# A change to a kernel

A Trainium2 kernel in Tile. Each change is traced through the code before it is run; then its result is given, and at the end why.

## The inputs

From the reference program:

~~~python
kernel_name = 'mk_gps_d1_gnn_r16_01db31'
~~~

The reference program's inputs, by name, type and shape:

~~~text
x: float32 [3125, 256]
src: int32 [53125]
dst: int32 [53125]
edge_weight: float32 [53125]
L0_gnn_W: float32 [256, 256]
L0_gnn_b: float32 [256]
L0_mix_Wq: float32 [256, 256]
L0_mix_Wk: float32 [256, 256]
L0_mix_Wv: float32 [256, 256]
L0_mix_Wm: float32 [256, 256]
L0_mix_W1: float32 [512, 512]
L0_mix_W2: float32 [512, 256]
L0_mix_g1: float32 [256]
L0_mix_b1: float32 [256]
L0_mix_g2: float32 [256]
L0_mix_b2: float32 [256]
L0_ffn_gate_w: float32 [256, 16]
L0_ffn_gate_b: float32 [16]
L0_ffn_w1: float32 [16, 256, 512]
L0_ffn_w2: float32 [16, 256, 512]
L0_ffn_w3: float32 [16, 512, 256]
~~~

## The kernel

This version passes the check below. Parts that the changes do not touch are left out, as marked.

~~~python
from contextlib import ExitStack, nullcontext
import concourse.bass as bass
import concourse.tile as tile
from concourse import mybir
from concourse._compat import with_exitstack
from concourse.masks import make_identity
F32 = mybir.dt.float32
BF16 = mybir.dt.bfloat16
I32 = mybir.dt.int32
AF = mybir.ActivationFunctionType
ALU = mybir.AluOpType
AX = mybir.AxisListType
PSUM = bass.MemoryType.PSUM
DRAM = bass.MemoryType.DRAM
N = 3125
C = 256
E = 53125
P = 128
V = 125
NT = N // V
H = 8
D = C // H
NE = 16
F = 512
BS = 256
LANES = 128
NB = (2 * N + NE * (BS - 1)) // BS
NL = NB * BS // LANES
SURE = 32
EJ = E // V
GN = 5
NG = N // GN
GC = NG // V
WIN = 128
PARTS = ((0, 8), (8, 16), (16, NT))
RND = 12582912.0
ATT_EPS = 1e-6
LN_EPS = 1e-5
GROUP = 4
@with_exitstack
def tile_gps_layer(ctx: ExitStack, tc: tile.TileContext, a: dict, out: bass.AP):
    nc = tc.nc
    const = ctx.enter_context(tc.tile_pool(name="const", bufs=1))
    small = ctx.enter_context(tc.tile_pool(name="small", bufs=4))
    dram = ctx.enter_context(tc.tile_pool(name="dram", bufs=1, space=DRAM))
    xn_d = dram.tile([NT * P, C], F32, name="xn_d")
    y_d = dram.tile([NT * P, C], F32, name="y_d")
    first_d = dram.tile([NG, 1], I32, name="first_d")
    adj_d = [dram.tile([P, 25, t1 - t0, P], F32, name=f"adj_d{i}") for i, (t0, t1) in enumerate(PARTS)]
    def row_bcast(src, n, name):
        t = const.tile([P, n], F32, name=name)
        nc.scalar.dma_start(t, bass.AP(tensor=src.tensor, offset=src.offset, ap=[[0, P], [1, n]]))
        return t
    def rsqrt(var, n):
        v = small.tile([P, NT], F32, name="rs_v")[:, :n]
        hv = small.tile([P, NT], F32, name="rs_h")[:, :n]
        bits = small.tile([P, NT], I32, name="rs_b")[:, :n]
        y = small.tile([P, NT], F32, name="rs_y")[:, :n]
        s = small.tile([P, NT], F32, name="rs_s")[:, :n]
        nc.vector.tensor_scalar(v, var, LN_EPS, None, op0=ALU.add)
        nc.vector.tensor_scalar(hv, v, -0.5, None, op0=ALU.mult)
        nc.vector.tensor_scalar(bits, v.bitcast(I32), 1, None, op0=ALU.logical_shift_right)
        nc.vector.tensor_scalar(y.bitcast(I32), bits, -1.0, float(0x5F3759DF), op0=ALU.mult, op1=ALU.add)
        for _ in range(3):
            nc.vector.tensor_tensor(s, y, y, op=ALU.mult)
            nc.vector.tensor_tensor(s, s, hv, op=ALU.mult)
            nc.vector.scalar_tensor_tensor(y, s, 1.5, y, op0=ALU.add, op1=ALU.mult)
        return y
    def stats(mv, src):
        st = small.tile([P, 6], F32, name="bn_st")
        nc.vector.bn_stats(st, src)
        nc.vector.bn_aggr(mv, st)
    def rounded(to, src, by, shift):
        nc.vector.tensor_scalar(to, src, 1.0 / by, -shift / by, op0=ALU.mult, op1=ALU.add)
        nc.vector.tensor_scalar(to, to, RND, RND, op0=ALU.add, op1=ALU.subtract)
    def placed(node, pool, shape, name):
        hi = pool.tile(shape, F32, name=f"{name}_a")
        rounded(hi, node, 125.0, 62.0)
        r = pool.tile(shape, F32, name=f"{name}_r")
        nc.vector.scalar_tensor_tensor(r, hi, -125.0, node, op0=ALU.mult, op1=ALU.add)
        t = pool.tile(shape, F32, name=f"{name}_t")
        rounded(t, r, 5.0, 2.0)
        nc.vector.scalar_tensor_tensor(r, t, -5.0, r, op0=ALU.mult, op1=ALU.add)
        row = pool.tile(shape, F32, name=f"{name}_p")
        nc.vector.scalar_tensor_tensor(row, r, 25.0, hi, op0=ALU.mult, op1=ALU.add)
        return t, r, row
    ident = const.tile([128, 128], F32, name="ident")
    make_identity(nc, ident)
    x_all = const.tile([P, NT, C], F32, name="x_all")
    iota_p = const.tile([128, P], F32, name="iota_p")
    nc.gpsimd.iota(iota_p, pattern=[[1, P]], base=0, channel_multiplier=0, allow_small_or_imprecise_dtypes=True)
    ones = const.tile([P, P], F32, name="ones")
    nc.gpsimd.memset(ones, 1.0)
    before = const.tile([V, V], F32, name="before")
    nc.gpsimd.affine_select(out=before, in_=ones[:V, :V], pattern=[[1, V]], compare_op=ALU.is_gt, fill=0.0,
                            base=0, channel_multiplier=-1)
    key_q = const.tile([128, GC, V], F32, name="key_q")
    key_l = const.tile([128, GC, V], F32, name="key_l")
    key_w = const.tile([128, GC, V], F32, name="key_w")
    loops = const.tile([1, 1], I32, name="loops")
    logits = const.tile([P, NT, NE], F32, name="logits")
    mv_g = const.tile([P, NT, 2], F32, name="mv_g")
    from_i = const.tile([LANES, NL], I32, name="from_i")
    to_i = const.tile([LANES, NL], I32, name="to_i")
    share = const.tile([LANES, NL], F32, name="share")
    eid = const.tile([1, NB], I32, name="eid")
    n_blk = const.tile([1, 1], I32, name="n_blk")
# ... lines 108 to 110 left out
    w_first = first.enter_context(tc.tile_pool(name="w_first", bufs=1))
    dst_sb = w_first.tile([V, EJ], I32, name="dst_sb")
# ... lines 113 to 115 left out
    wcat = w_first.tile([128, 2, 3 * C], F32, name="wcat")
    for i, name in enumerate(("gnn_WT", "Wk", "Wv")):
        nc.scalar.dma_start(wcat[:, :, i * C : (i + 1) * C], a[name].rearrange("(k p) o -> p k o", p=128))
    wq = w_first.tile([128, 2, C], F32, name="wq")
    nc.scalar.dma_start(wq, a["Wq"].rearrange("(k p) o -> p k o", p=128))
    wm = w_first.tile([128, 2, C], F32, name="wm")
    nc.scalar.dma_start(wm, a["Wm"].rearrange("(k p) o -> p k o", p=128))
    w1 = w_first.tile([128, 4, F], F32, name="w1")
    nc.scalar.dma_start(w1, a["W1"].rearrange("(k p) o -> p k o", p=128))
    w2 = w_first.tile([128, 4, C], F32, name="w2")
    nc.scalar.dma_start(w2, a["W2"].rearrange("(k p) o -> p k o", p=128))
    g1 = const.tile([128, 2], F32, name="g1")
    nc.scalar.dma_start(g1, a["g1"])
    b1 = const.tile([128, 2], F32, name="b1")
# ... lines 130 to 134 left out
    gate_w = const.tile([128, 2, NE], F32, name="gate_w")
    nc.scalar.dma_start(gate_w, a["gate_w"].rearrange("(k p) e -> p k e", p=128))
    cb = const.tile([P, C], F32, name="cb")
    nc.vector.tensor_tensor(cb, b2, gnn_b, op=ALU.add)
    xnT = w_first.tile([128, 2, NT * P], F32, name="xnT")
    y_all = w_first.tile([P, NT, C], F32, name="y_all")
    kvz = w_first.tile([128, 2, 132], F32, name="kvz")
    work = first.enter_context(tc.tile_pool(name="work", bufs=3))
    ps = ExitStack()
    adj_ps = ps.enter_context(tc.tile_pool(name="adj_ps", bufs=2, space=PSUM))
    a_ps = ps.enter_context(tc.tile_pool(name="a_ps", bufs=2, space=PSUM))
    kv = ExitStack()
    kv_ps = kv.enter_context(tc.tile_pool(name="kv_ps", bufs=1, space=PSUM))
    with tc.tile_pool(name="prep", bufs=1) as prep:
        thr = prep.tile([V, GC], F32, name="thr")
        nc.gpsimd.iota(thr, pattern=[[GN * V, GC]], base=0, channel_multiplier=GN,
                       allow_small_or_imprecise_dtypes=True)
        heads = prep.tile([V, V], F32, name="heads")
        d0 = prep.tile([V, 1], F32, name="d0")
        nc.vector.tensor_copy(d0, dst_sb[:, 0:1])
        nc.vector.tensor_scalar(heads, ident[:V, :V], d0, None, op0=ALU.mult)
        ph = adj_ps.tile([128, 4, P], F32, name="pa")[:V, 0, :V]
        nc.tensor.matmul(ph, lhsT=ones[:V, :V], rhs=heads, start=True, stop=True)
        cmp_h = prep.tile([V, GC, V], F32, name="cmp_h")
        row_f = prep.tile([V, GC], F32, name="row_f")
        shape = [V, GC, V]
# ... lines 161 to 164 left out
        row_i = prep.tile([V, GC], I32, name="row_i")
        nc.vector.tensor_copy(row_i, row_f)
        rows = prep.tile([V, GC, EJ], I32, name="rows")
# ... lines 168 to 171 left out
        cmp_r = prep.tile([V, GC, EJ], BF16, name="cmp_r")
        start_f = prep.tile([V, GC], F32, name="start_f")
        shape = [V, GC, EJ]
        nc.vector.tensor_tensor(cmp_r, rows, thr[:, :, None].to_broadcast(shape), op=ALU.is_lt)
        nc.vector.tensor_reduce(start_f, cmp_r, AX.X, ALU.add)
        nc.vector.scalar_tensor_tensor(start_f, row_f, float(EJ), start_f, op0=ALU.mult, op1=ALU.add)
        nc.vector.tensor_scalar(start_f, start_f, float(E - WIN), None, op0=ALU.min)
        start_i = prep.tile([V, GC], I32, name="start_i")
        nc.vector.tensor_copy(start_i, start_f)
        nc.sync.dma_start(first_d.rearrange("(i r) o -> r (i o)", r=V), start_i)
        win = prep.tile([V, GC, WIN, 3], I32, name="win")
# ... lines 183 to 186 left out
        shape = [V, GC, WIN]
        src_f = prep.tile(shape, F32, name="src_f")
        nc.vector.tensor_copy(src_f, win[:, :, :, 0])
        tile_s, _, row_s = placed(src_f, prep, shape, "src")
        dd = prep.tile(shape, F32, name="dd")
        nc.vector.tensor_tensor(dd, win[:, :, :, 1], thr[:, :, None].to_broadcast(shape), op=ALU.subtract)
        ok = prep.tile(shape, F32, name="ok")
        nc.vector.tensor_scalar(ok, dd, 0.0, None, op0=ALU.is_ge)
        nc.vector.scalar_tensor_tensor(ok, dd, float(GN - 1), ok, op0=ALU.is_le, op1=ALU.mult)
        key = prep.tile(shape, F32, name="key")
        nc.vector.scalar_tensor_tensor(key, tile_s, float(GN), dd, op0=ALU.mult, op1=ALU.add)
        nc.vector.scalar_tensor_tensor(key, key, 1.0, ok, op0=ALU.add, op1=ALU.mult)
        nc.vector.tensor_scalar(key, key, -1.0, None, op0=ALU.add)
        taken = prep.tile([V, 1], F32, name="taken")
        nc.vector.tensor_reduce(taken, ok.rearrange("p i e -> p (i e)"), AX.X, ALU.add)
        wgt = prep.tile(shape, F32, name="wgt")
        nc.vector.tensor_copy(wgt, win.bitcast(F32)[:, :, :, 2])
        for name, of, to in (("q", key, key_q), ("l", row_s, key_l), ("w", wgt, key_w)):
            for i0, n in ((0, 4), (4, 1)):
                pk = adj_ps.tile([128, 4, P], F32, name="pa")[:, :, :V]
# ... lines 207 to 209 left out
        pt = adj_ps.tile([128, 4, P], F32, name="pa")[0:1, 0, 0:1]
        nc.tensor.matmul(pt, lhsT=taken, rhs=ones[:V, 0:1], start=True, stop=True)
        missed = prep.tile([1, 1], F32, name="missed")
        nc.vector.tensor_scalar(missed, pt, float(E), float(EJ), op0=ALU.is_lt, op1=ALU.mult)
        nc.vector.tensor_copy(loops, missed)
    nbr = first.enter_context(tc.tile_pool(name="nbr", bufs=3))
    half = ExitStack()
    hot = half.enter_context(tc.tile_pool(name="hot", bufs=3))
    def adjacency(part, at, to):
        q, lo, w = (at(k.rearrange("p i r -> p (i r)")) for k in (key_q, key_l, key_w))
        n = q.shape[1]
        shape = [128, n, P]
        of = iota_p[:, None, :].to_broadcast(shape)
        hq = hot.tile([128, 4, P], F32, name="hq")
        nc.vector.tensor_tensor(hq[:, :n, :], of, q[:, :, None].to_broadcast(shape), op=ALU.is_equal)
        hl = hot.tile([128, 4, P], F32, name="hl")
        nc.vector.tensor_tensor(hl[:, :n, :], of, lo[:, :, None].to_broadcast(shape), op=ALU.is_equal)
        hw = hot.tile([128, 4, P], F32, name="hw")
        nc.gpsimd.tensor_tensor(hw[:, :n, :], hq[:, :n, :], w[:, :, None].to_broadcast(shape), op=ALU.mult)
        pa = adj_ps.tile([128, 4, P], F32, name="pa")
        for j in range(n):
            nc.tensor.matmul(pa[:, j, :], lhsT=hw[:, j, :], rhs=hl[:, j, :], start=True, stop=True)
        rows = hot.tile([128, 4, P], F32, name="adj")
# ... lines 233 to 235 left out
    for part, (t0, t1) in enumerate(PARTS):
# ... lines 237 to 245 left out
    def adjacencies(n):
        for _ in range(min(n, len(todo))):
            adjacency(*todo.pop(0))
    pkv = kv_ps.tile([128, 2, 129], F32, name="pkv")
    mv = w_first.tile([P, NT, 2], F32, name="mv")
    for t in range(NT):
# ... lines 252 to 257 left out
        xn = work.tile([P, C], F32, name="xn")
# ... lines 259 to 261 left out
        ptr = a_ps.tile([128, 2, P], F32, name="tok", bufs=3)
# ... lines 263 to 265 left out
        pyk = a_ps.tile([P, 2 * C], F32, name="big")
        pv = a_ps.tile([P, C], F32, name="tok", bufs=3)
# ... lines 268 to 273 left out
        v_sb = work.tile([P, 2, 129], F32, name="v_sb")
        nc.vector.memset(v_sb[:, :, 128:129], 1.0)
        nc.scalar.activation(v_sb[:, :, :128], pv.rearrange("p (c v) -> p c v", c=2), AF.Copy, scale=1.0 / N)
        ek = work.tile([P, C], F32, name="ek")
        nc.vector.tensor_scalar(ek, pyk[:, C:], 0.0, None, op0=ALU.min)
        nc.scalar.activation(ek, ek, AF.Exp)
        k_sb = work.tile([P, C], F32, name="k_sb")
# ... lines 281 to 284 left out
        nc.gpsimd.tensor_tensor(xn, xn, cb, op=ALU.add)
# ... lines 286 to 293 left out
    sel = loop.enter_context(tc.tile_pool(name="sel", bufs=1))
    at_f = const.tile([V, 1], F32, name="at_f")
    nc.gpsimd.iota(at_f, pattern=[[0, 1]], base=0, channel_multiplier=1, allow_small_or_imprecise_dtypes=True)
    n_loops = nc.values_load(loops[0:1, 0:1], min_val=0, max_val=EJ)
    with tc.For_i(0, n_loops, 1) as it:
        r = sel.tile([V, 3], I32, name="r")
        nc.sync.dma_start(r, a["edges"][bass.ds(it * V, V), :])
        dst_f = sel.tile([V, 1], F32, name="l_dst")
        nc.vector.tensor_copy(dst_f, r[:, 1:2])
        grp = sel.tile([V, 1], F32, name="l_grp")
        rounded(grp, dst_f, 5.0, 2.0)
        grp_i = sel.tile([V, 1], I32, name="l_grp_i")
        nc.vector.tensor_copy(grp_i, grp)
        at_i = sel.tile([V, 1], I32, name="l_at")
        nc.gpsimd.indirect_dma_start(out=at_i, out_offset=None, in_=first_d[:, :],
                                     in_offset=bass.IndirectOffsetOnAxis(ap=grp_i[:, 0:1], axis=0))
        past = sel.tile([V, 1], F32, name="l_past")
        nc.vector.tensor_tensor(past, at_f, at_i, op=ALU.subtract)
        nc.vector.tensor_scalar(at_f, at_f, float(V), None, op0=ALU.add)
        took = sel.tile([V, 1], F32, name="l_took")
        nc.vector.tensor_scalar(took, past, 0.0, None, op0=ALU.is_ge)
        nc.vector.scalar_tensor_tensor(took, past, float(WIN), took, op0=ALU.is_lt, op1=ALU.mult)
# ... lines 316 to 318 left out
        nc.vector.scalar_tensor_tensor(t_d, t_d, float(P), p_d, op0=ALU.mult, op1=ALU.add)
        row_d = sel.tile([V, 1], I32, name="l_row")
        nc.vector.tensor_copy(row_d, t_d)
        g = sel.tile([V, C], F32, name="l_g")
        nc.gpsimd.indirect_dma_start(out=g, out_offset=None, in_=y_d[:, :],
                                     in_offset=bass.IndirectOffsetOnAxis(ap=row_d[:, 0:1], axis=0))
        src1 = sel.tile([V, 1], F32, name="l_src")
# ... lines 326 to 328 left out
        for t in range(NT):
            one = sel.tile([V, P], F32, name="l_one")
            nc.vector.tensor_scalar(one, iota_p[:V, :], p_s, took, op0=ALU.is_equal, op1=ALU.mult)
            pg = a_ps.tile([P, C], F32, name="tok", bufs=3)
# ... lines 333 to 337 left out
    b_ps = ps.enter_context(tc.tile_pool(name="b_ps", bufs=1, space=PSUM))
    mix = half.enter_context(tc.tile_pool(name="mix", bufs=2))
    def neighbours(part, t):
        t0, t1 = PARTS[part]
        size = 125 * (t1 - t0) * P
        rows = nbr.tile([P, NT - PARTS[-1][0], P], F32, name="nbr")[:, : t1 - t0, :]
        flat = adj_d[part].rearrange("q a t l -> (q a t l)")[t * size : t * size + P * (t1 - t0) * P]
        nc.sync.dma_start(rows, flat.rearrange("(p t l) -> p t l", p=P, l=P))
        return rows
    def messages(part, t, n):
        t0, t1 = PARTS[part]
        pb = b_ps.tile([P, 2, C], F32, name="pb")
        for i in range(n):
            rows = neighbours(part, t + i)
            for k in range(t0, t1):
                nc.tensor.matmul(pb[:, i, :], lhsT=rows[:, k - t0, :], rhs=y_all[:, k, :],
                                 start=(k == t0 and i == 0), stop=(k == t1 - 1), skip_group_check=True)
        nc.vector.tensor_tensor(x_all[:, t : t + n, :], x_all[:, t : t + n, :], pb[:, :n, :], op=ALU.add)
    early = [(part, t, min(2, NT - t)) for part in range(len(PARTS) - 1) for t in range(0, NT, 2)]
    def mixer(t0, nt):
        w = nt * P
        c0 = t0 * P
        qT = mix.tile([128, 2, GROUP * P], F32, name="qT")
        for c in range(2):
            pq = a_ps.tile([128, 512], F32, name="big")
# ... lines 363 to 365 left out
            eq = mix.tile([128, GROUP * P], F32, name="eq")
# ... lines 367 to 369 left out
        mv = small.tile([P, GROUP, 2], F32, name="mv_m")
        mw = mix.tile([P, GROUP, C], F32, name="mw")
        for i in range(nt):
            cols = slice(i * P, (i + 1) * P)
            pm = a_ps.tile([P, 2, 132], F32, name="tok", bufs=3)
            for c in range(2):
                nc.tensor.matmul(pm[:, c, :], lhsT=qT[:, c, cols], rhs=kvz[:, c, :], start=True, stop=True)
            z = small.tile([P, H], F32, name="z")
# ... lines 378 to 380 left out
            msg = work.tile([P, C], F32, name="msg")
# ... lines 382 to 388 left out
            ptr = a_ps.tile([128, 2, P], F32, name="tok", bufs=3)
            for k in range(2):
                nc.tensor.transpose(ptr[:, k, :], msg[:, k * 128 : (k + 1) * 128], ident)
            msgT = work.tile([128, 2, P], F32, name="msgT")
            nc.scalar.copy(msgT, ptr)
            pw = a_ps.tile([P, C], F32, name="tok", bufs=3)
# ... lines 395 to 399 left out
        mT = mix.tile([128, 2, GROUP * P], F32, name="mT", bufs=1)
        for i in range(nt):
            nc.vector.tensor_scalar(mw[:, i, :], mw[:, i, :], mv[:, i, 0:1], rstd[:, i : i + 1],
                                    op0=ALU.subtract, op1=ALU.mult)
            ptr = a_ps.tile([128, 2, P], F32, name="tok", bufs=3)
# ... lines 405 to 409 left out
        hT = mix.tile([128, 4, GROUP * P], F32, name="hT", bufs=1)
        for j in range(4):
            ph = a_ps.tile([128, 512], F32, name="big")
# ... lines 413 to 417 left out
        mv2 = small.tile([P, GROUP, 2], F32, name="mv_m2")
        hw = mix.tile([P, GROUP, C], F32, name="mw")
        for i in range(nt):
            po = a_ps.tile([P, C], F32, name="tok", bufs=3)
# ... lines 422 to 442 left out
    dense = ExitStack()
    d_ps = dense.enter_context(tc.tile_pool(name="d_ps", bufs=3, space=PSUM))
    g_ps = dense.enter_context(tc.tile_pool(name="g_ps", bufs=2, space=PSUM))
    def last_messages(t):
        part = len(PARTS) - 1
        t0, t1 = PARTS[part]
        rows = neighbours(part, t)
        pg = d_ps.tile([P, C], F32, name="pg")
        for k in range(t0, t1):
            nc.tensor.matmul(pg, lhsT=rows[:, k - t0, :], rhs=y_all[:, k, :], start=(k == t0), stop=(k == t1 - 1))
        nc.vector.tensor_tensor(x_all[:, t, :], x_all[:, t, :], pg, op=ALU.add)
        stats(mv_g[:, t, :], x_all[:, t, :])
        nc.scalar.dma_start(out[t * P : (t + 1) * P, :], x_all[:, t, :])
    def gate(t0, n):
        rstd = rsqrt(mv_g[:, t0 : t0 + n, 1], n)
        for t in range(t0, t0 + n):
            xn = work.tile([P, C], F32, name="xn")
            nc.vector.tensor_scalar(xn, x_all[:, t, :], mv_g[:, t, 0:1], rstd[:, t - t0 : t - t0 + 1],
                                    op0=ALU.subtract, op1=ALU.mult)
            nc.sync.dma_start(xn_d[t * P : (t + 1) * P, :], xn)
            ptr = g_ps.tile([128, 2, P], F32, name="ptr")
            for k in range(2):
                nc.tensor.transpose(ptr[:, k, :], xn[:, k * 128 : (k + 1) * 128], ident)
            xT = work.tile([128, 2, P], F32, name="msgT")
            nc.scalar.copy(xT, ptr)
            pl = g_ps.tile([P, NE], F32, name="pl")
            for k in range(2):
                nc.tensor.matmul(pl, lhsT=xT[:, k, :], rhs=gate_w[:, k, :], start=(k == 0), stop=(k == 1))
            nc.vector.tensor_tensor(logits[:, t, :], pl, gate_b, op=ALU.add)
    done = 0
    for t in range(NT):
        last_messages(t)
        if t - done >= 5:
            gate(done, 5)
            done += 5
    gate(done, NT - done)
    dense.close()
    first.close()
    ew = ctx.enter_context(tc.tile_pool(name="ew", bufs=6))
    with tc.tile_pool(name="route", bufs=1) as route, tc.tile_pool(name="r_work", bufs=3) as r_work, tc.tile_pool(
        name="r_ps", bufs=1, space=PSUM
    ) as r_ps:
        full = [V, NT, NE]
        def over_e(t):
            return t[:, :, None].to_broadcast(full)
        def over_t(t):
            return t[:, None, :].to_broadcast(full)
        def top(name):
            return route.tile([V, NT], F32, name=name)
        prb = route.tile(full, F32, name="prb")
        tmp = route.tile(full, F32, name="tmp")
        m = top("m")
        nc.vector.tensor_reduce(m, logits[:V], AX.X, ALU.max)
        nc.vector.tensor_tensor(prb, logits[:V], over_e(m), op=ALU.subtract)
        nc.scalar.activation(prb, prb, AF.Exp)
        nc.vector.tensor_reduce(m, prb, AX.X, ALU.add)
        nc.vector.reciprocal(m, m)
        nc.vector.tensor_tensor(prb, prb, over_e(m), op=ALU.mult)
        rev = route.tile([V, NE], F32, name="rev")
        nc.gpsimd.iota(rev, pattern=[[-1, NE]], base=NE, channel_multiplier=0, allow_small_or_imprecise_dtypes=True)
        hot, val = [], []
        for i in range(2):
            v = top(f"val{i}")
            nc.vector.tensor_reduce(v, prb, AX.X, ALU.max)
            nc.vector.tensor_tensor(tmp, prb, over_e(v), op=ALU.is_equal)
            nc.vector.tensor_tensor(tmp, tmp, over_t(rev), op=ALU.mult)
            r = top(f"idx{i}")
            nc.vector.tensor_reduce(r, tmp, AX.X, ALU.max)
            o = route.tile(full, F32, name=f"hot{i}")
            nc.vector.tensor_tensor(o, over_t(rev), over_e(r), op=ALU.is_equal)
            if i == 0:
                nc.vector.scalar_tensor_tensor(prb, o, -2.0, prb, op0=ALU.mult, op1=ALU.add)
            hot.append(o)
            val.append(v)
        s = top("sum")
        nc.vector.tensor_tensor(s, val[0], val[1], op=ALU.add)
        nc.vector.reciprocal(s, s)
        prob = route.tile([V, NT, 2], F32, name="prob")
        for i in range(2):
            nc.vector.tensor_tensor(prob[:, :, i], val[i], s, op=ALU.mult)
        both = route.tile(full, F32, name="both")
        nc.vector.tensor_tensor(both, hot[0], hot[1], op=ALU.add)
        both_f = both.rearrange("p t e -> p (t e)")
        p_in = r_ps.tile(full, F32, name="p_in")
        nc.tensor.matmul(p_in.rearrange("p t e -> p (t e)"), lhsT=before, rhs=both_f, start=True, stop=True)
        p_all = r_ps.tile(full, F32, name="p_all")
        nc.tensor.matmul(p_all.rearrange("p t e -> p (t e)"), lhsT=ones[:V, :V], rhs=both_f, start=True, stop=True)
        cum = route.tile([V, NT + 1, NE], F32, name="cum")
        nc.vector.memset(cum[:, 0, :], 0.0)
        for t in range(NT):
            nc.vector.tensor_tensor(cum[:, t + 1, :], cum[:, t, :], p_all[:, t, :], op=ALU.add)
        cnt_i = route.tile([V, NE], I32, name="cnt_i")
        nc.vector.tensor_scalar(cnt_i, cum[:, NT, :], float(BS - 1), None, op0=ALU.add)
        blk_i = route.tile([V, NE], I32, name="blk_i")
        nc.vector.tensor_scalar(blk_i, cnt_i, 8, None, op0=ALU.logical_shift_right)
        blk = route.tile([V, NE + 1], F32, name="blk")
        nc.vector.memset(blk[:, 0:1], 0.0)
        for e in range(NE):
            nc.vector.tensor_tensor(blk[:, e + 1 : e + 2], blk[:, e : e + 1], blk_i[:, e : e + 1], op=ALU.add)
        b_id = route.tile([1, NB], F32, name="b_id")
        nc.gpsimd.iota(b_id, pattern=[[1, NB]], base=0, channel_multiplier=0, allow_small_or_imprecise_dtypes=True)
        past = route.tile([1, NB, NE], F32, name="past")
        nc.vector.tensor_tensor(past, b_id[:, :, None].to_broadcast([1, NB, NE]),
                                blk[0:1, None, 1:].to_broadcast([1, NB, NE]), op=ALU.is_ge)
        eid_f = route.tile([1, NB], F32, name="eid_f")
        nc.vector.tensor_reduce(eid_f, past, AX.X, ALU.add)
        nc.vector.tensor_scalar(eid, eid_f, float(NE - 1), None, op0=ALU.min)
        nc.vector.tensor_copy(n_blk, blk[0:1, NE:])
        base = route.tile([V, NE], F32, name="base")
        nc.vector.tensor_scalar(base, blk[:, :NE], float(BS), None, op0=ALU.mult)
        place = route.tile(full, F32, name="place")
        nc.vector.tensor_tensor(place, p_in, cum[:, :NT, :], op=ALU.add)
        nc.vector.tensor_tensor(place, place, over_t(base), op=ALU.add)
        pos_f = route.tile([V, NT, 2], F32, name="pos_f")
        for i in range(2):
            nc.vector.tensor_tensor(tmp, place, hot[i], op=ALU.mult)
            nc.vector.tensor_reduce(pos_f[:, :, i], tmp, AX.X, ALU.add)
        pos = route.tile([V, NT, 2], I32, name="pos")
        nc.vector.tensor_copy(pos, pos_f)
        blk_of = route.tile([V, NT, 2], I32, name="blk_of")
        nc.vector.tensor_scalar(blk_of, pos, 7, None, op0=ALU.logical_shift_right)
        blk_f = route.tile([V, NT, 2], F32, name="blk_f")
        nc.vector.tensor_copy(blk_f, blk_of)
        nc.vector.scalar_tensor_tensor(pos_f, blk_f, float(-LANES), pos_f, op0=ALU.mult, op1=ALU.add)
        lane_i = route.tile([V, LANES], F32, name="lane_i")
        nc.gpsimd.iota(lane_i, pattern=[[1, LANES]], base=0, channel_multiplier=0, allow_small_or_imprecise_dtypes=True)
        row_1 = route.tile([V, NT], F32, name="row_1")
        nc.gpsimd.iota(row_1, pattern=[[P, NT]], base=1, channel_multiplier=1, allow_small_or_imprecise_dtypes=True)
        places = r_ps.tile([LANES, 2, NL], F32, name="places")
        n_at, at_once = 0, 5
        for t in range(0, NT, at_once):
            shape = [V, at_once * 2, LANES]
            lane = r_work.tile(shape, F32, name="lane", bufs=2)
            nc.vector.tensor_tensor(
                lane, lane_i[:, None, :].to_broadcast(shape),
                pos_f.rearrange("p t i -> p (t i)")[:, t * 2 : (t + at_once) * 2, None].to_broadcast(shape),
                op=ALU.is_equal)
            shape = [V, at_once * 2, NL]
            at_b = r_work.tile(shape, F32, name="at_b", bufs=2)
            nc.vector.tensor_tensor(
                at_b, lane_i[:, None, :NL].to_broadcast(shape),
                blk_f.rearrange("p t i -> p (t i)")[:, t * 2 : (t + at_once) * 2, None].to_broadcast(shape),
                op=ALU.is_equal)
            both_b = r_work.tile([V, at_once * 2, 2, NL], F32, name="both_b", bufs=2)
            for i in range(2):
                shape = [V, at_once, NL]
                nc.gpsimd.tensor_tensor(both_b[:, i::2, 0, :], at_b[:, i::2, :],
                                        row_1[:, t : t + at_once, None].to_broadcast(shape), op=ALU.mult)
                nc.vector.tensor_tensor(both_b[:, i::2, 1, :], at_b[:, i::2, :],
                                        prob[:, t : t + at_once, i, None].to_broadcast(shape), op=ALU.mult)
            for i in range(at_once * 2):
                nc.tensor.matmul(places, lhsT=lane[:, i, :], rhs=both_b[:, i, :, :],
                                 start=(n_at == 0), stop=(n_at == 2 * NT - 1))
                n_at += 1
        nc.scalar.copy(share, places[:, 1, :])
        got = route.tile([LANES, NL], F32, name="got")
        nc.vector.tensor_copy(got, places[:, 0, :])
        nc.vector.tensor_scalar(from_i, got, -1.0, 0.0, op0=ALU.add, op1=ALU.max)
        spare = route.tile([LANES, 1], F32, name="spare")
        nc.gpsimd.iota(spare, pattern=[[0, 1]], base=NT * P + 1, channel_multiplier=1,
                       allow_small_or_imprecise_dtypes=True)
        empty = route.tile([LANES, NL], F32, name="empty")
        nc.vector.tensor_scalar(empty, got, 0.0, spare, op0=ALU.is_equal, op1=ALU.mult)
        nc.vector.scalar_tensor_tensor(to_i, got, -1.0, empty, op0=ALU.add, op1=ALU.add)
    with tc.tile_pool(name="ex", bufs=2) as ex, tc.tile_pool(name="e_ps", bufs=2, space=PSUM) as e_ps:
        def experts(b0, b1):
            loaded = None
            rows, weights, xTs, hids = {}, {}, {}, {}
            def fetch(b):
                nonlocal loaded
                xb = ex.tile([LANES, 2, C], F32, name="xb", bufs=4)
                for r in range(2):
                    at = from_i[:, 2 * b + r : 2 * b + r + 1]
                    nc.gpsimd.indirect_dma_start(out=xb[:, r, :], out_offset=None, in_=xn_d[:, :],
                                                 in_offset=bass.IndirectOffsetOnAxis(ap=at, axis=0))
                with tc.issue_after(loaded.ins) if loaded is not None else nullcontext():
                    e = nc.sync.value_load(eid[0:1, b : b + 1], min_val=0, max_val=NE - 1)
                wt = ew.tile([128, 3, 2 * F], F32, name="wt")
                loaded = nc.sync.dma_start(wt, a["w123"][bass.ds(e, 1)].rearrange("o p (w f) -> p (o w) f", w=3))
                weights[b], rows[b] = wt, xb
            def turn(b):
                xb = rows.pop(b)
                ptr = e_ps.tile([128, 2, BS], F32, name="ptr")
                for k in range(2):
                    for r in range(2):
                        nc.tensor.transpose(ptr[:, k, r * LANES : (r + 1) * LANES],
                                            xb[:, r, k * 128 : (k + 1) * 128], ident)
                xTs[b] = ex.tile([128, 2, BS], F32, name="xTb")
                nc.vector.tensor_copy(xTs[b], ptr)
            def up(b, half):
                pre = []
                for i in range(2):
                    p = e_ps.tile([128, 2, BS], F32, name=f"ph{i}")
# ... lines 636 to 641 left out
                if half == 0:
                    hids[b] = ex.tile([128, 4, BS], F32, name="hid")
# ... lines 644 to 646 left out
            def down(b):
                po = e_ps.tile([LANES, 2, C], F32, name="po")
                yb = ex.tile([LANES, 2, C], F32, name="yb")
                for r in range(2):
                    for k in range(4):
                        nc.tensor.matmul(po[:, r, :], lhsT=hids[b][:, k, r * LANES : (r + 1) * LANES],
                                         rhs=weights[b][:, 2, k * C : (k + 1) * C], start=(k == 0), stop=(k == 3))
                    at = 2 * b + r
                    nc.vector.tensor_scalar(yb[:, r, :], po[:, r, :], share[:, at : at + 1], None, op0=ALU.mult)
                    nc.gpsimd.indirect_dma_start(out=out[:, :],
                                                 out_offset=bass.IndirectOffsetOnAxis(ap=to_i[:, at : at + 1], axis=0),
                                                 in_=yb[:, r, :], in_offset=None, compute_op=ALU.add)
# ... lines 659 to 675 left out
def kernel(**inputs):
# ... lines 677 to 694 left out
    for name, v in given.items():
        v = np.ascontiguousarray(v)
        arrays[f"in_{name}"] = v
        aps[name] = nc.dram_tensor(f"in_{name}", v.shape, mybir.dt.from_np(v.dtype), kind="ExternalInput").ap()
    out = nc.dram_tensor("out", (NT * P + LANES, C), F32, kind="ExternalOutput").ap()
# ... lines 700 to 702 left out
    rows = r.results[0]["out"][: NT * P].reshape(NT, P, C)[:, :V]
    return rows.reshape(NT, 5, 25, C).transpose(2, 0, 1, 3).reshape(N, C)
~~~

## The check

Each version is built for the chip and then run in the instruction-level simulator with its race detector on. The run must end, and the outputs must be finite and agree with the reference within bounds. A version can fail by a data race, a semaphore race, a deadlock, NaN or inf, wrong values, a read of memory that it has not written, or a refusal by the build. The simulator fills memory that was never written with NaN and refuses most reads of bytes that still belong to an earlier tile. Tile gives a tile its slot at its first write; tiles of one tag take their slots in the order in which the code first writes them, while other ready work may be reordered; a deadlock over slots is found when the kernel is built.

## Change 1, to the kernel above

~~~diff
--- before.py
+++ after.py
@@ -33,6 +33,7 @@
 GC = NG // V
 WIN = 128
 PARTS = ((0, 8), (8, 16), (16, NT))
+XW = C + 4
 RND = 12582912.0
 ATT_EPS = 1e-6
 LN_EPS = 1e-5
@@ -43,7 +44,7 @@
     const = ctx.enter_context(tc.tile_pool(name="const", bufs=1))
     small = ctx.enter_context(tc.tile_pool(name="small", bufs=4))
     dram = ctx.enter_context(tc.tile_pool(name="dram", bufs=1, space=DRAM))
-    xn_d = dram.tile([NT * P, C], F32, name="xn_d")
+    xn_d = dram.tile([NT * P, 2, XW], F32, name="xn_d")
     y_d = dram.tile([NT * P, C], F32, name="y_d")
     first_d = dram.tile([NG, 1], I32, name="first_d")
     adj_d = [dram.tile([P, 25, t1 - t0, P], F32, name=f"adj_d{i}") for i, (t0, t1) in enumerate(PARTS)]
@@ -102,7 +103,6 @@
     mv_g = const.tile([P, NT, 2], F32, name="mv_g")
     from_i = const.tile([LANES, NL], I32, name="from_i")
     to_i = const.tile([LANES, NL], I32, name="to_i")
-    share = const.tile([LANES, NL], F32, name="share")
     eid = const.tile([1, NB], I32, name="eid")
     n_blk = const.tile([1, 1], I32, name="n_blk")
     nc.scalar.dma_start(out[NT * P :, :].rearrange("p (k c) -> p k c", k=2),
@@ -453,13 +453,93 @@
         nc.vector.tensor_tensor(x_all[:, t, :], x_all[:, t, :], pg, op=ALU.add)
         stats(mv_g[:, t, :], x_all[:, t, :])
         nc.scalar.dma_start(out[t * P : (t + 1) * P, :], x_all[:, t, :])
+    route = ctx.enter_context(tc.tile_pool(name="route", bufs=1, side="right"))
+    steps = ctx.enter_context(tc.tile_pool(name="steps", bufs=2, side="right"))
+    rev = route.tile([V, NE], F32, name="rev")
+    nc.gpsimd.iota(rev, pattern=[[-1, NE]], base=NE, channel_multiplier=0, allow_small_or_imprecise_dtypes=True)
+    before_h = route.tile([V, V], BF16, name="before_h")
+    nc.vector.tensor_copy(before_h, before)
+    ones_h = route.tile([V, V], BF16, name="ones_h")
+    nc.vector.tensor_copy(ones_h, ones[:V, :V])
+    hot = route.tile([V, NT, 2, NE], F32, name="hot")
+    seen = route.tile([V, NT + 1, NE], BF16, name="seen")
+    nc.vector.memset(seen[:, 0, :], 0.0)
+    ahead = route.tile([V, NT, 2], F32, name="ahead")
+    lanes = route.tile([V, NT * 2, 2, LANES], BF16, name="lanes")
+    number = route.tile([V, NT, 2], I32, name="number")
+    nc.gpsimd.iota(number, pattern=[[2 * P, NT], [1, 2]], base=1, channel_multiplier=2)
+    part_i = route.tile([V, 2, NT * 2], I32, name="part_i")
+    flat = number.rearrange("p t i -> p (t i)")
+    nc.vector.tensor_scalar(part_i[:, 0, :], flat, -128, None, op0=ALU.bitwise_and)
+    nc.vector.tensor_scalar(part_i[:, 1, :], flat, 127, None, op0=ALU.bitwise_and)
+    parts = route.tile([V, 2, NT * 2], F32, name="parts")
+    nc.vector.tensor_copy(parts, part_i)
+    def routing(t0, n):
+        full = [V, n, NE]
+        tiles = slice(t0, t0 + n)
+        def over_e(t):
+            return t[:, :, None].to_broadcast(full)
+        def over_t(t):
+            return t[:, None, :].to_broadcast(full)
+        def step(name, shape=full, dt=F32):
+            return steps.tile([V, 5, *shape[2:]], dt, name=name)[:, :n]
+        prb, tmp, m = step("prb"), step("tmp"), step("m", [V, n])
+        nc.vector.tensor_reduce(m, logits[:V, tiles, :], AX.X, ALU.max)
+        nc.vector.tensor_tensor(prb, logits[:V, tiles, :], over_e(m), op=ALU.subtract)
+        nc.scalar.activation(prb, prb, AF.Exp)
+        nc.vector.tensor_reduce(m, prb, AX.X, ALU.add)
+        nc.vector.reciprocal(m, m)
+        nc.vector.tensor_tensor(prb, prb, over_e(m), op=ALU.mult)
+        val = step("val", [V, n, 2])
+        r = step("idx", [V, n])
+        for i in range(2):
+            nc.vector.tensor_reduce(val[:, :, i], prb, AX.X, ALU.max)
+            nc.vector.tensor_tensor(tmp, prb, over_e(val[:, :, i]), op=ALU.is_equal)
+            nc.vector.tensor_tensor(tmp, tmp, over_t(rev), op=ALU.mult)
+            nc.vector.tensor_reduce(r, tmp, AX.X, ALU.max)
+            nc.vector.tensor_tensor(hot[:, tiles, i, :], over_t(rev), over_e(r), op=ALU.is_equal)
+            if i == 0:
+                nc.vector.scalar_tensor_tensor(prb, hot[:, tiles, 0, :], -2.0, prb, op0=ALU.mult, op1=ALU.add)
+        both = step("both", dt=BF16)
+        nc.vector.tensor_tensor(both, hot[:, tiles, 0, :], hot[:, tiles, 1, :], op=ALU.add)
+        for i in range(n):
+            nc.vector.tensor_tensor(seen[:, t0 + i + 1, :], seen[:, t0 + i, :], both[:, i, :], op=ALU.add)
+        rank = r_ps.tile([V, 5, NE], F32, name="rank")[:, :n, :]
+        nc.tensor.matmul(rank, lhsT=before_h, rhs=both, start=True, stop=False)
+        nc.tensor.matmul(rank, lhsT=ones_h, rhs=seen[:, tiles, :], start=False, stop=True)
+        s = step("sum", [V, n])
+        nc.vector.tensor_tensor(s, val[:, :, 0], val[:, :, 1], op=ALU.add)
+        nc.vector.reciprocal(s, s)
+        nc.vector.tensor_tensor(val, val, s[:, :, None].to_broadcast([V, n, 2]), op=ALU.mult)
+        to = xn_d.rearrange("(t p) i c -> p t i c", p=P)
+        for i, queue in enumerate((nc.scalar, nc.sync)):
+            queue.dma_start(to[:V, tiles, i, C : C + 1], val[:, :, i : i + 1])
+        at = step("at", [V, n, 2])
+        for i in range(2):
+            nc.vector.tensor_tensor(tmp, rank, hot[:, tiles, i, :], op=ALU.mult)
+            nc.vector.tensor_reduce(at[:, :, i], tmp, AX.X, ALU.add)
+        at_i, up_i = step("at_i", [V, n, 2], I32), step("up_i", [V, n, 2], I32)
+        nc.vector.tensor_copy(at_i, at)
+        nc.vector.tensor_scalar(up_i, at_i, 7, None, op0=ALU.logical_shift_right)
+        nc.vector.tensor_copy(ahead[:, tiles, :], up_i)
+        nc.vector.scalar_tensor_tensor(at, ahead[:, tiles, :], float(-LANES), at, op0=ALU.mult, op1=ALU.add)
+        shape = [V, 2 * n, LANES]
+        one = steps.tile([V, 10, LANES], BF16, name="one")[:, : 2 * n, :]
+        nc.vector.tensor_tensor(one, iota_p[:V, None, :].to_broadcast(shape),
+                                at.rearrange("p t i -> p (t i)")[:, :, None].to_broadcast(shape), op=ALU.is_equal)
+        pair = slice(2 * t0, 2 * (t0 + n))
+        last = t0 + n == NT
+        for h in range(2):
+            engine = nc.vector if last and h else nc.gpsimd
+            engine.tensor_tensor(lanes[:, pair, h, :], one,
+                                 parts[:, h, pair, None].to_broadcast(shape), op=ALU.mult)
     def gate(t0, n):
         rstd = rsqrt(mv_g[:, t0 : t0 + n, 1], n)
         for t in range(t0, t0 + n):
             xn = work.tile([P, C], F32, name="xn")
             nc.vector.tensor_scalar(xn, x_all[:, t, :], mv_g[:, t, 0:1], rstd[:, t - t0 : t - t0 + 1],
                                     op0=ALU.subtract, op1=ALU.mult)
-            nc.sync.dma_start(xn_d[t * P : (t + 1) * P, :], xn)
+            nc.sync.dma_start(xn_d[t * P : (t + 1) * P, :, :C], xn[:, None, :].to_broadcast([P, 2, C]))
             ptr = g_ps.tile([128, 2, P], F32, name="ptr")
             for k in range(2):
                 nc.tensor.transpose(ptr[:, k, :], xn[:, k * 128 : (k + 1) * 128], ident)
@@ -469,151 +549,82 @@
             for k in range(2):
                 nc.tensor.matmul(pl, lhsT=xT[:, k, :], rhs=gate_w[:, k, :], start=(k == 0), stop=(k == 1))
             nc.vector.tensor_tensor(logits[:, t, :], pl, gate_b, op=ALU.add)
-    done = 0
+        routing(t0, n)
+    r_ps = dense.enter_context(tc.tile_pool(name="r_ps", bufs=1, space=PSUM))
+    batches = [(0, 5), (5, 5), (10, 5), (15, 5), (20, 3), (23, 2)]
     for t in range(NT):
         last_messages(t)
-        if t - done >= 5:
-            gate(done, 5)
-            done += 5
-    gate(done, NT - done)
+        if t == sum(batches[0]):
+            gate(*batches.pop(0))
+    gate(*batches.pop(0))
+    total = r_ps.tile([V, 5, NE], F32, name="rank")[:, 0, :]
+    nc.tensor.matmul(total, lhsT=ones_h, rhs=seen[:, NT, :], start=True, stop=True)
+    cnt_i = route.tile([V, NE], I32, name="cnt_i")
+    nc.vector.tensor_scalar(cnt_i, total, float(BS - 1), None, op0=ALU.add)
+    blk_i = route.tile([V, NE], I32, name="blk_i")
+    nc.vector.tensor_scalar(blk_i, cnt_i, 8, None, op0=ALU.logical_shift_right)
+    blk = route.tile([V, 5, 8 + NE], F32, name="blk")
+    nc.vector.memset(blk, 0.0)
+    nc.vector.tensor_copy(blk[:, 0, 8:], blk_i)
+    for i in range(4):
+        nc.vector.tensor_tensor(blk[:, i + 1, 8:], blk[:, i, 8:], blk[:, i, 8 - (1 << i) : 8 + NE - (1 << i)],
+                                op=ALU.add)
+    end = blk[:, 4, 8:]
+    base = route.tile([V, NE], F32, name="base")
+    nc.vector.scalar_tensor_tensor(base, blk[:, 0, 8:], -1.0, end, op0=ALU.mult, op1=ALU.add)
+    nc.vector.tensor_scalar(base, base, float(BS // LANES), None, op0=ALU.mult)
+    shape = [V, NT * 2, NE]
+    picked = route.tile(shape, F32, name="picked")
+    nc.vector.tensor_tensor(picked, hot.rearrange("p t i e -> p (t i) e"), base[:, None, :].to_broadcast(shape),
+                            op=ALU.mult)
+    col = route.tile([V, NT * 2], F32, name="col")
+    nc.vector.tensor_reduce(col, picked, AX.X, ALU.add)
+    nc.vector.tensor_tensor(col, col, ahead.rearrange("p t i -> p (t i)"), op=ALU.add)
+    places = d_ps.tile([P, C], F32, name="pg")[:, :NL]
+    at_once = 10
+    for j in range(0, NT * 2, at_once):
+        shape = [V, at_once, NL]
+        at_b = steps.tile(shape, BF16, name="at_b")
+        nc.vector.tensor_tensor(at_b, iota_p[:V, None, :NL].to_broadcast(shape),
+                                col[:, j : j + at_once, None].to_broadcast(shape), op=ALU.is_equal)
+        for i in range(j, j + at_once):
+            for h in range(2):
+                nc.tensor.matmul(places, lhsT=lanes[:, i, h, :], rhs=at_b[:, i - j, :],
+                                 start=(i == 0 and h == 0), stop=(i == NT * 2 - 1 and h == 1))
+        if j == 0:
+            b_id = route.tile([1, NB], F32, name="b_id")
+            nc.gpsimd.iota(b_id, pattern=[[1, NB]], base=0, channel_multiplier=0,
+                           allow_small_or_imprecise_dtypes=True)
+            shape = [1, NB, NE]
+            past = route.tile(shape, F32, name="past")
+            nc.vector.tensor_tensor(past, b_id[:, :, None].to_broadcast(shape), end[0:1, None, :].to_broadcast(shape),
+                                    op=ALU.is_ge)
+            eid_f = route.tile([1, NB], F32, name="eid_f")
+            nc.vector.tensor_reduce(eid_f, past, AX.X, ALU.add)
+            nc.vector.tensor_scalar(eid, eid_f, float(NE - 1), None, op0=ALU.min)
+            nc.vector.tensor_copy(n_blk, end[0:1, NE - 1 :])
+    nc.vector.tensor_scalar(from_i, places, -1.0, 0.0, op0=ALU.add, op1=ALU.max)
+    row_i = route.tile([LANES, NL], I32, name="row_i")
+    nc.vector.tensor_scalar(row_i, from_i, 1, None, op0=ALU.logical_shift_right)
+    spare = route.tile([LANES, 1], F32, name="spare")
+    nc.gpsimd.iota(spare, pattern=[[0, 1]], base=NT * P, channel_multiplier=1, allow_small_or_imprecise_dtypes=True)
+    empty = route.tile([LANES, NL], F32, name="empty")
+    nc.vector.tensor_scalar(empty, places, 0.0, spare, op0=ALU.is_equal, op1=ALU.mult)
+    nc.vector.tensor_tensor(to_i, row_i, empty, op=ALU.add)
     dense.close()
     first.close()
     ew = ctx.enter_context(tc.tile_pool(name="ew", bufs=6))
-    with tc.tile_pool(name="route", bufs=1) as route, tc.tile_pool(name="r_work", bufs=3) as r_work, tc.tile_pool(
-        name="r_ps", bufs=1, space=PSUM
-    ) as r_ps:
-        full = [V, NT, NE]
-        def over_e(t):
-            return t[:, :, None].to_broadcast(full)
-        def over_t(t):
-            return t[:, None, :].to_broadcast(full)
-        def top(name):
-            return route.tile([V, NT], F32, name=name)
-        prb = route.tile(full, F32, name="prb")
-        tmp = route.tile(full, F32, name="tmp")
-        m = top("m")
-        nc.vector.tensor_reduce(m, logits[:V], AX.X, ALU.max)
-        nc.vector.tensor_tensor(prb, logits[:V], over_e(m), op=ALU.subtract)
-        nc.scalar.activation(prb, prb, AF.Exp)
-        nc.vector.tensor_reduce(m, prb, AX.X, ALU.add)
-        nc.vector.reciprocal(m, m)
-        nc.vector.tensor_tensor(prb, prb, over_e(m), op=ALU.mult)
-        rev = route.tile([V, NE], F32, name="rev")
-        nc.gpsimd.iota(rev, pattern=[[-1, NE]], base=NE, channel_multiplier=0, allow_small_or_imprecise_dtypes=True)
-        hot, val = [], []
-        for i in range(2):
-            v = top(f"val{i}")
-            nc.vector.tensor_reduce(v, prb, AX.X, ALU.max)
-            nc.vector.tensor_tensor(tmp, prb, over_e(v), op=ALU.is_equal)
-            nc.vector.tensor_tensor(tmp, tmp, over_t(rev), op=ALU.mult)
-            r = top(f"idx{i}")
-            nc.vector.tensor_reduce(r, tmp, AX.X, ALU.max)
-            o = route.tile(full, F32, name=f"hot{i}")
-            nc.vector.tensor_tensor(o, over_t(rev), over_e(r), op=ALU.is_equal)
-            if i == 0:
-                nc.vector.scalar_tensor_tensor(prb, o, -2.0, prb, op0=ALU.mult, op1=ALU.add)
-            hot.append(o)
-            val.append(v)
-        s = top("sum")
-        nc.vector.tensor_tensor(s, val[0], val[1], op=ALU.add)
-        nc.vector.reciprocal(s, s)
-        prob = route.tile([V, NT, 2], F32, name="prob")
-        for i in range(2):
-            nc.vector.tensor_tensor(prob[:, :, i], val[i], s, op=ALU.mult)
-        both = route.tile(full, F32, name="both")
-        nc.vector.tensor_tensor(both, hot[0], hot[1], op=ALU.add)
-        both_f = both.rearrange("p t e -> p (t e)")
-        p_in = r_ps.tile(full, F32, name="p_in")
-        nc.tensor.matmul(p_in.rearrange("p t e -> p (t e)"), lhsT=before, rhs=both_f, start=True, stop=True)
-        p_all = r_ps.tile(full, F32, name="p_all")
-        nc.tensor.matmul(p_all.rearrange("p t e -> p (t e)"), lhsT=ones[:V, :V], rhs=both_f, start=True, stop=True)
-        cum = route.tile([V, NT + 1, NE], F32, name="cum")
-        nc.vector.memset(cum[:, 0, :], 0.0)
-        for t in range(NT):
-            nc.vector.tensor_tensor(cum[:, t + 1, :], cum[:, t, :], p_all[:, t, :], op=ALU.add)
-        cnt_i = route.tile([V, NE], I32, name="cnt_i")
-        nc.vector.tensor_scalar(cnt_i, cum[:, NT, :], float(BS - 1), None, op0=ALU.add)
-        blk_i = route.tile([V, NE], I32, name="blk_i")
-        nc.vector.tensor_scalar(blk_i, cnt_i, 8, None, op0=ALU.logical_shift_right)
-        blk = route.tile([V, NE + 1], F32, name="blk")
-        nc.vector.memset(blk[:, 0:1], 0.0)
-        for e in range(NE):
-            nc.vector.tensor_tensor(blk[:, e + 1 : e + 2], blk[:, e : e + 1], blk_i[:, e : e + 1], op=ALU.add)
-        b_id = route.tile([1, NB], F32, name="b_id")
-        nc.gpsimd.iota(b_id, pattern=[[1, NB]], base=0, channel_multiplier=0, allow_small_or_imprecise_dtypes=True)
-        past = route.tile([1, NB, NE], F32, name="past")
-        nc.vector.tensor_tensor(past, b_id[:, :, None].to_broadcast([1, NB, NE]),
-                                blk[0:1, None, 1:].to_broadcast([1, NB, NE]), op=ALU.is_ge)
-        eid_f = route.tile([1, NB], F32, name="eid_f")
-        nc.vector.tensor_reduce(eid_f, past, AX.X, ALU.add)
-        nc.vector.tensor_scalar(eid, eid_f, float(NE - 1), None, op0=ALU.min)
-        nc.vector.tensor_copy(n_blk, blk[0:1, NE:])
-        base = route.tile([V, NE], F32, name="base")
-        nc.vector.tensor_scalar(base, blk[:, :NE], float(BS), None, op0=ALU.mult)
-        place = route.tile(full, F32, name="place")
-        nc.vector.tensor_tensor(place, p_in, cum[:, :NT, :], op=ALU.add)
-        nc.vector.tensor_tensor(place, place, over_t(base), op=ALU.add)
-        pos_f = route.tile([V, NT, 2], F32, name="pos_f")
-        for i in range(2):
-            nc.vector.tensor_tensor(tmp, place, hot[i], op=ALU.mult)
-            nc.vector.tensor_reduce(pos_f[:, :, i], tmp, AX.X, ALU.add)
-        pos = route.tile([V, NT, 2], I32, name="pos")
-        nc.vector.tensor_copy(pos, pos_f)
-        blk_of = route.tile([V, NT, 2], I32, name="blk_of")
-        nc.vector.tensor_scalar(blk_of, pos, 7, None, op0=ALU.logical_shift_right)
-        blk_f = route.tile([V, NT, 2], F32, name="blk_f")
-        nc.vector.tensor_copy(blk_f, blk_of)
-        nc.vector.scalar_tensor_tensor(pos_f, blk_f, float(-LANES), pos_f, op0=ALU.mult, op1=ALU.add)
-        lane_i = route.tile([V, LANES], F32, name="lane_i")
-        nc.gpsimd.iota(lane_i, pattern=[[1, LANES]], base=0, channel_multiplier=0, allow_small_or_imprecise_dtypes=True)
-        row_1 = route.tile([V, NT], F32, name="row_1")
-        nc.gpsimd.iota(row_1, pattern=[[P, NT]], base=1, channel_multiplier=1, allow_small_or_imprecise_dtypes=True)
-        places = r_ps.tile([LANES, 2, NL], F32, name="places")
-        n_at, at_once = 0, 5
-        for t in range(0, NT, at_once):
-            shape = [V, at_once * 2, LANES]
-            lane = r_work.tile(shape, F32, name="lane", bufs=2)
-            nc.vector.tensor_tensor(
-                lane, lane_i[:, None, :].to_broadcast(shape),
-                pos_f.rearrange("p t i -> p (t i)")[:, t * 2 : (t + at_once) * 2, None].to_broadcast(shape),
-                op=ALU.is_equal)
-            shape = [V, at_once * 2, NL]
-            at_b = r_work.tile(shape, F32, name="at_b", bufs=2)
-            nc.vector.tensor_tensor(
-                at_b, lane_i[:, None, :NL].to_broadcast(shape),
-                blk_f.rearrange("p t i -> p (t i)")[:, t * 2 : (t + at_once) * 2, None].to_broadcast(shape),
-                op=ALU.is_equal)
-            both_b = r_work.tile([V, at_once * 2, 2, NL], F32, name="both_b", bufs=2)
-            for i in range(2):
-                shape = [V, at_once, NL]
-                nc.gpsimd.tensor_tensor(both_b[:, i::2, 0, :], at_b[:, i::2, :],
-                                        row_1[:, t : t + at_once, None].to_broadcast(shape), op=ALU.mult)
-                nc.vector.tensor_tensor(both_b[:, i::2, 1, :], at_b[:, i::2, :],
-                                        prob[:, t : t + at_once, i, None].to_broadcast(shape), op=ALU.mult)
-            for i in range(at_once * 2):
-                nc.tensor.matmul(places, lhsT=lane[:, i, :], rhs=both_b[:, i, :, :],
-                                 start=(n_at == 0), stop=(n_at == 2 * NT - 1))
-                n_at += 1
-        nc.scalar.copy(share, places[:, 1, :])
-        got = route.tile([LANES, NL], F32, name="got")
-        nc.vector.tensor_copy(got, places[:, 0, :])
-        nc.vector.tensor_scalar(from_i, got, -1.0, 0.0, op0=ALU.add, op1=ALU.max)
-        spare = route.tile([LANES, 1], F32, name="spare")
-        nc.gpsimd.iota(spare, pattern=[[0, 1]], base=NT * P + 1, channel_multiplier=1,
-                       allow_small_or_imprecise_dtypes=True)
-        empty = route.tile([LANES, NL], F32, name="empty")
-        nc.vector.tensor_scalar(empty, got, 0.0, spare, op0=ALU.is_equal, op1=ALU.mult)
-        nc.vector.scalar_tensor_tensor(to_i, got, -1.0, empty, op0=ALU.add, op1=ALU.add)
     with tc.tile_pool(name="ex", bufs=2) as ex, tc.tile_pool(name="e_ps", bufs=2, space=PSUM) as e_ps:
         def experts(b0, b1):
             loaded = None
             rows, weights, xTs, hids = {}, {}, {}, {}
             def fetch(b):
                 nonlocal loaded
-                xb = ex.tile([LANES, 2, C], F32, name="xb", bufs=4)
+                xb = ex.tile([LANES, 2, XW], F32, name="xb", bufs=4)
                 for r in range(2):
                     at = from_i[:, 2 * b + r : 2 * b + r + 1]
-                    nc.gpsimd.indirect_dma_start(out=xb[:, r, :], out_offset=None, in_=xn_d[:, :],
+                    nc.gpsimd.indirect_dma_start(out=xb[:, r, :], out_offset=None,
+                                                 in_=xn_d.rearrange("n i c -> (n i) c"),
                                                  in_offset=bass.IndirectOffsetOnAxis(ap=at, axis=0))
                 with tc.issue_after(loaded.ins) if loaded is not None else nullcontext():
                     e = nc.sync.value_load(eid[0:1, b : b + 1], min_val=0, max_val=NE - 1)
@@ -621,7 +632,7 @@
                 loaded = nc.sync.dma_start(wt, a["w123"][bass.ds(e, 1)].rearrange("o p (w f) -> p (o w) f", w=3))
                 weights[b], rows[b] = wt, xb
             def turn(b):
-                xb = rows.pop(b)
+                xb = rows[b]
                 ptr = e_ps.tile([128, 2, BS], F32, name="ptr")
                 for k in range(2):
                     for r in range(2):
@@ -652,7 +663,7 @@
                         nc.tensor.matmul(po[:, r, :], lhsT=hids[b][:, k, r * LANES : (r + 1) * LANES],
                                          rhs=weights[b][:, 2, k * C : (k + 1) * C], start=(k == 0), stop=(k == 3))
                     at = 2 * b + r
-                    nc.vector.tensor_scalar(yb[:, r, :], po[:, r, :], share[:, at : at + 1], None, op0=ALU.mult)
+                    nc.vector.tensor_scalar(yb[:, r, :], po[:, r, :], rows[b][:, r, C : C + 1], None, op0=ALU.mult)
                     nc.gpsimd.indirect_dma_start(out=out[:, :],
                                                  out_offset=bass.IndirectOffsetOnAxis(ap=to_i[:, at : at + 1], axis=0),
                                                  in_=yb[:, r, :], in_offset=None, compute_op=ALU.add)
~~~

### Trace

1. Hunks in order.
- `XW = C + 4` = 260.
- `xn_d` becomes `[NT * P, 2, XW]` in DRAM: two rows per token, each 260 floats.
- `share` is removed.
- New SBUF pools `route` (bufs 1) and `steps` (bufs 2), both `side="right"`; tiles `rev`, `before_h`, `ones_h`, `hot`, `seen`, `ahead`, `lanes`, `number`, `part_i`, `parts`; function `routing`, with PSUM tag `rank` and a DMA of `val` into column `C` of `xn_d`.
- `gate` writes `xn_d[..., :, :C]` with a broadcast source and then calls `routing`.
- `r_ps` joins `dense`; batches are now a list; counts, prefix sum, `col`, `places` (tag `pg`), `eid`, `from_i`, `to_i` are computed before `dense.close()`; the old route block goes.
- `xb` becomes `[LANES, 2, XW]`; the gather reads `xn_d.rearrange("n i c -> (n i) c")`.
- `turn` keeps `rows[b]`; `down` takes its scale from `rows[b][:, r, C : C + 1]`.

2. Batch loop. `sum(batches[0])` gives 5, 10, 15, 20, 23, 25. At t=5 `gate(0, 5)` runs, at t=10 `gate(5, 5)`, at t=20 `gate(15, 5)`, at t=23 `gate(20, 3)`, which needs tiles 20..22, all finished. At t=24 the head is (23, 2), sum 25, no match; the call after the loop pops it. The list is never empty when indexed, and tiles 0..24 are each gated once.

3. PSUM banks. `d_ps` has tag `pg` × 3 bufs = 3 banks. `g_ps` has `ptr` and `pl` × 2 bufs = 4 banks. `r_ps` has `rank` × 1 = 1 bank. The total is 8, exactly the limit. The closing of `ps` is in left-out lines; since the passing version holds 7 banks here, the earlier pools cannot all be open. `rank` is 5×16×4 = 320 bytes, `places` is NL floats: NB = (6250+4080)//256 = 40, NL = 80, within 256 columns. The banks fit if `ps` is shut.

4. `rank` slot with one buffer. Writers are the two matmuls, `start=True` then `start=False` on the same columns; readers are the two `tensor_tensor(tmp, rank, hot...)` in the same call. The next `rank`, and finally `total`, is written only after those readers in program order, so no slot cycle arises. Each reader has one PSUM tensor input.

5. SBUF. `route` and `steps` now live beside `first`. Per partition: `lanes` 50×2×128×2 = 25600 B, `hot` 3200, `picked` 3200, `past` 2560, `seen` 832, the rest about 3.5 KiB; `steps` about 2×(2560+1600+1100) = 10.5 KiB. That is about 49 KiB. The larger printed `first` tiles are `wcat` 6144, `wq`/`wm` 4096, `w1` 8192, `w2` 4096, `xnT` 25600, `y_all` 25600, `nbr` 13824 and `work` about 18 KiB; with the smaller ones and `const` at about 38 KiB that is near 145 KiB, so about 194 KiB with the new pools, provided `half` is closed in left-out lines. In the expert phase `ew` is 6×12288 = 72 KiB, plus `ex`, `const` and 49 KiB, under 208 KiB. The full total cannot be formed; a refusal is possible, not shown.

6. Exactness in BF16. `seen` counts per partition at most 25, `both` is 0 or 1. `number` = 256t + 2p + i + 1, at most 6144+248+2 = 6394. The high part is a multiple of 128 up to 49×128, six significant bits; the low part is at most 127. Both are exact in BF16, and `places` sums them in fp32. Whether the builder accepts `-128` as a bitwise immediate, or flags the BF16 add into `seen` as low precision, the Trainium skill does not say.

7. Indices. `rank` = earlier partitions in the tile plus all partitions of earlier tiles, matching the old `p_in + cum`. The prefix sum shifts by 1, 2, 4, 8; the last step reads `blk[:, 3, 0:16]`, whose first 8 columns are zero from the memset. `base` = 2×(end − blocks), `col` = base + rank>>7, lane = rank mod 128. `from_i` = number − 1 = 2(128t+p) + i, the row index in `(n i)`; `row_i` = 128t + p. An empty place gives `from_i` 0, `row_i` 0, `to_i` = 3200 + lane, a spare row. The old zero `share` is gone, but spare rows are dropped by `[: NT * P]`. The arithmetic agrees with the old one.

8. Who writes the bytes of `xn_d` that the gather reads? The writers are
`nc.sync.dma_start(xn_d[t * P : (t + 1) * P, :, :C], ...)`, columns 0..255, and
`queue.dma_start(to[:V, tiles, i, C : C + 1], val[:, :, i : i + 1])`, column 256 only, for p < 125.
The two ranges are disjoint. The reader is `indirect_dma_start(out=xb[:, r, :], in_=xn_d.rearrange("n i c -> (n i) c"), ...)`, with `xb[:, r, :]` 260 wide. Block 0, r=0, lane 0 fetches some row 256t+2p+i, bytes 0..1039 of it. Bytes 0..1023 are `xn`, bytes 1024..1027 are the share, bytes 1028..1039 (columns 257, 258, 259) have no writer in any printed line. No hunk of the diff adds a fill, and the unchanged code knew `xn_d` as 256 wide. The same holds for a middle block and for the last, and for empty lanes, which fetch row 0. Every gathered row therefore includes 12 bytes of DRAM that were never written, beginning with the first `fetch`.

9. Where do those bytes go? They land in `xb[:, r, 257:260]`. `turn` transposes `xb[:, r, k * 128 : (k + 1) * 128]` for k = 0, 1, columns 0..255; `down` reads column 256. No printed compute reads 257..259, so the NaN fill does not reach `out`. It does sit in the source view of the gather, as does column 256 of rows p = 125..127, which no index selects. The fault is thus in the DMA read itself: a read of unwritten memory that carries NaN into `xb`.

10. Lifetime of `xb`. It is now held until `down(b)`, with 4 slots. `fetch(b+4)` must follow `down(b)` in a workable order; the schedule in `experts` is left out, so this stays open. Dependencies between the `xn_d` writes and the gather are tracked through the DRAM tile.

11. Engines. The GpSimd `tensor_tensor` into `lanes` uses SBUF operands only; `places` and `total` are read by VectorE alone. All two-input VectorE ops start at partition 0.

12. Weighing. The routing logic, banks and slots check out. Build refusals (space, immediates) and an `xb` slot deadlock are possible but rest on unseen lines. The certain item on every schedule is step 8: the first gather reads pad columns 257..259 that nothing wrote. It could be tolerated because the values are never used, or be reported as NaN on the way, but the forecast is a failure at the first gather for a read of unwritten memory.

Verdict before the run: it reads memory that it has not written, or goes out of bounds (chance of passing: 36 in 100).

### Result

The version produced NaN or inf.

~~~text
NonfiniteError: xn_d_63 has 384 nan elements, 1.153846153846154% of the runs that the gather moves
~~~

## Trying a fix

Step 8 found this fault: 384 is 128 gathered rows times 3 pads, and 3 of 260 is the reported 1.153846%. `XW = C + 4` is the line at fault. Every gathered column needs a writer; `XW = C + 1` keeps the share beside its row and removes only unused padding.

~~~diff
--- before.py
+++ after.py
@@ -34,5 +34,5 @@
 WIN = 128
 PARTS = ((0, 8), (8, 16), (16, NT))
-XW = C + 4
+XW = C + 1
 RND = 12582912.0
 ATT_EPS = 1e-6
~~~

Each selected row now has 257 columns: 256 from `gate` and one share from `routing`. `xn_d`, `xb` and both gather views take the same width, so row numbers still agree, and the tiles shrink. The row pitch becomes 1028 bytes, still aligned for F32. Rows 125 to 127 of a tile keep an unwritten share, but no index selects them. A later race or wrong value could have been hidden, since the first run stopped at a gather. Chance of passing: 84 in 100.

The patched version passed the check.

The run confirms that no gathered run now carries NaN and that later stages pass; it also shows that the unwritten column 256 of rows 125..127 needs no fill. The patched version was not run on a chip. The patch cures the fault, since the unwritten bytes are no longer read. It gives up the 1040-byte row pitch; writing `C:` in `routing` from a broadcast `val` would be another place to mend, untested.

## Why change 1 failed

The rule comes from the message: the runs that a gather moves must be finite, whether or not anything uses them later. In the original kernel rows were `C` wide and `gate` wrote every column, so the gather found no pad.

By the printed code only the checker objects to the pad: the gather stays inside `xn_d`, and no compute reads the extra columns of `xb`. No chip run of this version is shown.

The trace in hindsight. Step 8 decided it, and it holds. Step 12 expected a report of an unwritten read; the check reported NaN, which step 12 listed only as an alternative.

The count leaves no room for column 256 of rows p = 125..127, which agrees with step 9: the reported gather did not move them. The patched version leaves them unwritten and passes.

Steps 3, 5 and 10 rested on left-out lines, step 6 on unknown builder behaviour. The failing version built and ran to a gather, which settles the 8 banks, SBUF space, the `-128` immediate, the BF16 add into `seen` and the `xb` slot deadlock. The pass of the patched version bears out the index arithmetic of step 7.

To carry over. When a change widens the rows of a DRAM tile that an indirect DMA gathers whole, list the columns each writer covers and compare them with the gathered width. Pad columns of an F32 tile without a writer fail the simulator's check as NaN at the gather, even if no compute reads them.
